# A change to a kernel

A Trainium2 kernel in Tile. Each change is traced through the code before it is run; then its result is given, and at the end why.

## The inputs

The reference program's inputs, by name, type and shape:

~~~text
L0_attn_a_x: float32 [4, 1024, 256]
L0_attn_a_W_dq: float32 [128, 256]
L0_attn_a_W_uq: float32 [256, 128]
L0_attn_a_W_dkv: float32 [128, 256]
L0_attn_a_W_uk: float32 [256, 128]
L0_attn_a_W_uv: float32 [256, 128]
L0_attn_a_W_o: float32 [256, 256]
L0_attn_b_conv_w: float32 [256, 4]
L0_attn_b_Wq: float32 [256, 128]
L0_attn_b_Wk: float32 [256, 128]
L0_attn_b_Wv: float32 [256, 256]
L0_attn_b_Wb: float32 [256, 4]
L0_attn_b_Wg: float32 [256, 256]
L0_attn_b_norm_w: float32 [64]
L0_attn_b_Wo: float32 [256, 256]
L0_ffn_wf: float32 [256, 256]
L0_ffn_uf: float32 [256, 256]
L0_ffn_bf: float32 [256]
L0_ffn_wi: float32 [256, 256]
L0_ffn_ui: float32 [256, 256]
L0_ffn_bi: float32 [256]
L0_ffn_wc: float32 [256, 256]
L0_ffn_uc: float32 [256, 256]
L0_ffn_bc: float32 [256]
L0_ffn_wo: float32 [256, 256]
L0_ffn_uo: float32 [256, 256]
L0_ffn_bo: float32 [256]
L0_ffn_in_c: float32 [256]
~~~

## The kernel

This version passes the check below. Parts that the changes do not touch are left out, as marked.

~~~python
import math
from contextlib import ExitStack
import concourse.bass as bass
import concourse.tile as tile
from concourse import mybir
from concourse.bass import ds
from concourse.masks import make_identity
from concourse._compat import with_exitstack
F32 = mybir.dt.float32
BF16 = mybir.dt.bfloat16
AF = mybir.ActivationFunctionType
ALU = mybir.AluOpType
AX = mybir.AxisListType
PSUM = bass.MemoryType.PSUM
P = 128
B, T, C = 4, 1024, 256
KC = C // P
TT = 32
NTL = T // TT
EPS = 1e-5
NEG = -1e30
NH, HS = 16, 16
QL = KVL = 128
H, DK, DV = 4, 32, 64
class Ctx:
    pass
def layer_norm_T(k, pool, psp, x, c0, c1, dst, off=None, tag="ps1"):
    nc = k.nc
    for g0 in range(c0, c1, 4):
        n = min(4, c1 - g0)
        stats = pool.tile([P, 4, 6], F32, tag="ln_stats", name="ln_stats")
        mv = pool.tile([P, 4, 2], F32, tag="ln_mv", name="ln_mv")
        rs = pool.tile([P, 4], F32, tag="ln_rs", name="ln_rs")
        for ci in range(n):
            nc.vector.bn_stats(stats[:, ci, :], x[:, g0 + ci, :])
            nc.vector.bn_aggr(mv[:, ci, :], stats[:, ci, :])
        nc.gpsimd.tensor_scalar(rs[:, :n], mv[:, :n, 1], EPS, None, ALU.add)
        nc.gpsimd.tensor_tensor(rs[:, :n], rs[:, :n], k.mhalf[:, 0:n], ALU.pow)
        for cp in range(n // 2):
            c = g0 + 2 * cp
            ps = psp.tile([P, KC, 2, P], F32, tag=tag, name="ln_ps")
            for ci in range(2):
                xn = pool.tile([P, C], F32, tag="ln_xn", name="ln_xn")
                i = 2 * cp + ci
                nc.vector.tensor_scalar(
                    xn, x[:, g0 + i, :], mv[:, i, 0:1], rs[:, i : i + 1], ALU.subtract, ALU.mult
                )
                for kc in range(KC):
                    o = ps[:, kc, ci, :]
                    if off is not None:
                        o = ps[:, kc].rearrange("p c t -> p (c t)").rearrange(
                            "p (b c t) -> p b c t", b=B, c=2
                        )[:, :, ci, :]
                    nc.tensor.transpose(o, xn[:, ds(kc * P, P)], k.ident)
            if off is None:
                nc.scalar.copy(dst[:, :, c : c + 2, :], ps)
            else:
                nc.scalar.copy(
                    dst[:, :, :, ds(off + c * TT, 2 * TT)],
                    ps.rearrange("p k c t -> p k (c t)").rearrange("p k (b t) -> p k b t", b=B),
                )
def attention(k, w, x):
# ... lines 63 to 256 stand in the diff
            yt = sm.tile([P, 4, 4, HS], F32, tag="yt", name="yt")
# ... lines 258 to 264 stand in the diff
                    nc.sync.dma_start(
# ... lines 266 to 331 stand in the diff
        big = es.enter_context(tc.tile_pool(name="f_big", bufs=2))
        sm = es.enter_context(tc.tile_pool(name="f_sm", bufs=3))
        pps = es.enter_context(tc.tile_pool(name="f_ps", bufs=8, space=PSUM))
        dr = es.enter_context(tc.tile_pool(name="f_dram", bufs=2, space=bass.MemoryType.DRAM))
        xnT = big.tile([P, KC, NTL, P], F32, tag="xnT", name="xnT", bufs=1)
        layer_norm_T(k, sm, pps, k.X, 0, NTL, xnT)
        cur = None
        for t in range(B):
            x = xnT.rearrange("p k c (b t) -> p k c b t", b=B)[:, :, :, t, :]
            new = big.tile([P, KC, T], F32, tag="c", name="c")
            for n in range(T // 512):
                cols, tiles = ds(n * 512, 512), ds(n * 16, 16)
                for m in range(KC):
                    act = []
                    for gate, fn in (("f", AF.Sigmoid), ("i", AF.Sigmoid), ("c", AF.Tanh)):
                        ps = pps.tile([P, 512], F32, tag="ps1", name="ps_gate")
                        for kc in range(KC):
                            nc.tensor.matmul(
                                ps, f["w" + gate][:, kc, ds(m * P, P)], x[:, kc, tiles, :],
                                start=kc == 0, stop=t == 0 and kc == KC - 1,
                            )
                        if t > 0:
                            for kc in range(KC):
                                nc.tensor.matmul(
                                    ps, f["u" + gate][:, kc, ds(m * P, P)], cur[:, kc, cols],
                                    start=False, stop=kc == KC - 1,
                                )
                        bias = f[("z" if t == 0 else "b") + gate]
                        a = sm.tile([P, 512], F32, tag="g" + gate, name="gate")
                        nc.scalar.activation(a, ps, fn, bias=bias[:, m : m + 1])
                        act.append(a)
                    nc.gpsimd.tensor_tensor(act[1], act[1], act[2], ALU.mult)
                    if t == 0:
                        nc.vector.scalar_tensor_tensor(
                            new[:, m, cols], act[0], f["in_c"][:, m : m + 1], act[1], ALU.mult, ALU.add
                        )
                    else:
                        nc.vector.tensor_tensor(act[0], act[0], cur[:, m, cols], ALU.mult)
                        nc.vector.tensor_tensor(new[:, m, cols], act[0], act[1], ALU.add)
            cur = new
        def extra(q):
            ps = pps.tile([P, C], F32, tag="ps1", name="ps_e")
            for kc in range(KC):
                nc.tensor.matmul(ps, cur[:, kc, ds(q * P, P)], f["uo"][:, kc, :], start=kc == 0, stop=kc == KC - 1)
            e = sm.tile([P, C], F32, tag="e", name="e")
            nc.vector.tensor_tensor(e, ps, f["bo"], ALU.add)
            d = dr.tile([P, C], F32, tag="ed", name="ed")
            nc.sync.dma_start(out=d, in_=e)
            e4 = sm.tile([P, 4, C], F32, tag="e4", name="e4")
            for b in range(B):
# ... lines 382 to 386 left out
        for c in range(NTL):
            if c % 4 == 0 and c // 4 + 2 < NTL // 4:
                es4.append(extra(c // 4 + 2))
            ps = pps.tile([P, C], F32, tag="ps1", name="ps_h")
            for kc in range(KC):
                nc.tensor.matmul(ps, xnT[:, kc, c], f["wo"][:, kc, :], start=kc == 0, stop=kc == KC - 1)
            h = sm.tile([P, C], F32, tag="h", name="h")
            nc.vector.tensor_tensor(h, ps, es4[c // 4][:, c % 4, :], ALU.add)
            nc.scalar.activation(h, h, AF.Tanh)
            xs = k.X[:, c, :]
            nc.gpsimd.tensor_tensor(xs, xs, h, ALU.add)
            if out is not None and c % 4 == 3:
                store(k, out, c // 4)
def store(k, out, q):
    for b in range(B):
        k.nc.sync.dma_start(
            out=out[b, ds(q * 4 * TT, 4 * TT), :].rearrange("(c t) d -> t c d", t=TT),
            in_=k.X[ds(b * TT, TT), ds(4 * q, 4), :],
        )
def delta_net(k, w):
    nc, tc = k.nc, k.tc
    GT = 8
    SUB = 7
    LAG = GT + SUB + 3
    W = TT + 1
    with ExitStack() as es:
        wp = es.enter_context(tc.tile_pool(name="d_w", bufs=1))
        hp = es.enter_context(tc.tile_pool(name="d_h", bufs=6))
        big = es.enter_context(tc.tile_pool(name="d_big", bufs=1))
        sm = es.enter_context(tc.tile_pool(name="d_sm", bufs=1))
        kp = es.enter_context(tc.tile_pool(name="d_keep", bufs=LAG))
        dr = es.enter_context(tc.tile_pool(name="d_dram", bufs=2, space=bass.MemoryType.DRAM))
        pps = es.enter_context(tc.tile_pool(name="d_ps", bufs=2, space=PSUM))
        pzu = es.enter_context(tc.tile_pool(name="d_psz", bufs=1, space=PSUM))
        poo = es.enter_context(tc.tile_pool(name="d_pso", bufs=1, space=PSUM))
        pq = es.enter_context(tc.tile_pool(name="d_ps4", bufs=1, space=PSUM))
        wa = wp.tile([P, KC, 2 * P + H], F32, name="wa")
        wv = wp.tile([P, KC, C], F32, name="wv")
        wg = wp.tile([P, KC, C], F32, name="wg")
        wo = wp.tile([P, KC, C], F32, name="wo")
        cw = wp.tile([P, KC, 4], F32, name="cw")
        normw = wp.tile([P, 1], F32, name="normw")
        for dst, n in (
            (cw, "conv_w"), (wa[:, :, 0:P], "Wk"), (wa[:, :, P : 2 * P], "Wq"),
            (wa[:, :, 2 * P :], "Wb"), (wv, "Wv"), (wg, "Wg"), (wo, "Wo"),
        ):
            nc.sync.dma_start(out=dst, in_=w[n].rearrange("(k p) m -> p k m", p=P))
        for i in range(2):
            nc.sync.dma_start(out=normw[ds(i * DV, DV), :], in_=w["norm_w"].unsqueeze(1))
        nc.vector.tensor_scalar(wo, wo, normw, None, ALU.mult)
        half = wp.tile([P, H], F32, name="half")
        nc.gpsimd.memset(half, 0.5)
        mp = wp.tile([P, B, TT], F32, name="mp")
        nc.gpsimd.memset(mp, 1.0)
        nc.gpsimd.affine_select(
            out=mp, in_=mp, compare_op=ALU.is_ge, fill=0.0, base=0,
            pattern=[[TT, B], [1, TT]], channel_multiplier=-1,
        )
        nc.gpsimd.affine_select(
            out=mp, in_=mp, compare_op=ALU.is_ge, fill=0.0, base=0,
            pattern=[[-TT, B], [0, TT]], channel_multiplier=1,
        )
        inv = [wp.tile([P, H, P], F32, name=f"inv{i}") for i in range(3)]
        for t in inv:
            nc.gpsimd.memset(t, 0.0)
        sbd = wp.tile([P, B, C], F32, name="sbd")
        nc.gpsimd.memset(sbd, 0.0)
        hist = wp.tile([P, KC, B, 3], F32, name="hist")
# ... lines 455 to 457 left out
        blocks = [Ctx() for _ in range(NTL // BT)]
        tiles = [Ctx() for _ in range(NTL)]
        groups = [Ctx() for _ in range(NTL // GT)]
        def stats(n, i):
            bl = blocks[n]
            c = n * BT + 2 * i
            st = sm.tile([P, 2, 6], F32, tag="stats", name="stats")
            bl.mv = sm.tile([P, 2, 2], F32, tag="mv", name="mv", bufs=2)
            for j in range(2):
                nc.vector.bn_stats(st[:, j, :], k.X[:, c + j, :])
                nc.vector.bn_aggr(bl.mv[:, j, :], st[:, j, :])
        def spread(n):
            bl = blocks[n]
            rs = bl.rs = sm.tile([P, 2, 2], F32, tag="rs", name="rs")
# ... lines 472 to 475 left out
        def norm(n, i):
# ... lines 477 to 482 left out
            for j in range(2):
                xn = sm.tile([P, C], F32, tag="xn", name="xn", bufs=2)
# ... lines 485 to 519 left out
        def project(dst, c, wt):
            for kc in range(KC):
                nc.tensor.matmul(dst, hT(c, kc), wt[:, kc, :], start=kc == 0, stop=kc == KC - 1)
# ... lines 523 to 547 left out
        def vals(c):
            r = tiles[c]
            pv = pps.tile([P, C], F32, tag="ps1", name="ps_v")
            project(pv, c, wv)
            r.v = sm.tile([P, C], F32, tag="v", name="v", bufs=2)
            nc.scalar.copy(r.v, pv)
        def turn(c):
            r = tiles[c]
            pt = pps.tile([P, 2, P], F32, tag="ps1", name="ps_T")
            nc.tensor.transpose(pt[:, 0, :], r.k, k.ident)
            nc.tensor.transpose(pt[:, 1, :], r.q[:, 0:P], k.ident)
            r.T = kp.tile([P, 2, P], F32, tag="T", name="T")
            nc.scalar.copy(r.T, pt)
        def products(c):
            r, g = tiles[c], groups[c // GT]
            r.ps = pq.tile([P, H, 512], F32, tag="ps4", name="ps_p")
            for h in range(H):
                rows = ds(DK * h, DK)
# ... lines 566 to 571 left out
            at = sm.tile([P, H, B, W], F32, tag="at", name="at")
# ... lines 573 to 592 left out
        def substitution(g):
            m = g.m
            g.c = sm.tile([P, 2, TT], F32, tag="gc", name="gc")
            diag = m.rearrange("p j i -> p (j i)")[:, ds(0, TT, step=W + 1)]
# ... lines 597 to 605 left out
            def finish(c0, n):
                cols = m[:, :, ds(c0, n)]
# ... lines 608 to 610 left out
                nc.gpsimd.affine_select(
                    out=cols, in_=cols, compare_op=ALU.is_ge, fill=0.0, base=c0,
                    pattern=[[-1, TT], [1, n]], channel_multiplier=0,
# ... lines 614 to 630 left out
            g.d = dr.tile([GT, B, H, TT, TT], F32, tag="md", name="md")
# ... lines 632 to 655 left out
        def from_state(t):
# ... lines 657 to 662 left out
            for a, dst in ((0, pz), (1, r.po)):
                for b in range(B):
                    cols = ds(b * TT, TT)
                    nc.tensor.matmul(
                        dst[cols, :], r.T[:, a, cols], sbd[:, b, :], start=True, stop=a == 0,
                        skip_group_check=a == 1,
# ... lines 669 to 673 left out
        def solve(t):
            r = tiles[t]
            pu = pzu.tile([P, C], F32, tag="zu", name="ps_u")
            for h in range(H):
                cols = ds(h * DV, DV)
                nc.tensor.matmul(pu[:, cols], r.inv[:, h, :], r.z[:, cols], start=True, stop=True)
            r.u = sm.tile([P, C], F32, tag="u", name="u")
            nc.scalar.copy(r.u, pu)
        def state(t):
            r = tiles[t]
            if t == NTL - 1:
                return
            pd = pq.tile([P, B, 512], F32, tag="ps4", name="ps_d")
            for b in range(B):
                rows = ds(b * TT, TT)
                nc.tensor.matmul(pd[:, b, 0:C], r.k[rows, :], r.u[rows, :], start=True, stop=True)
            for h in range(H):
                rows, cols = ds(DK * h, DK), ds(DV * h, DV)
                nc.vector.tensor_tensor(
                    sbd[rows, :, cols], sbd[rows, :, cols], pd[rows, :, cols], ALU.add
                )
        def gate(t):
            r = tiles[t]
            pg = pps.tile([P, C], F32, tag="ps1", name="ps_g")
            project(pg, t, wg)
            r.gs = sm.tile([P, C], F32, tag="gs", name="gs", bufs=2)
            nc.scalar.activation(r.gs, pg, AF.Silu)
        def within(t):
            r = tiles[t]
            for h in range(H):
                cols = ds(h * DV, DV)
                nc.tensor.matmul(
                    r.po[:, cols], r.pm[:, h, :], r.u[:, cols], start=t == 0, stop=True,
                    skip_group_check=True,
                )
            r.osq = sm.tile([P, H, DV], F32, tag="osq", name="osq")
            nc.scalar.activation(r.osq.rearrange("p h d -> p (h d)"), r.po, AF.Square)
        def scale(t):
            r = tiles[t]
            r.og = sm.tile([P, H, DV], F32, tag="og", name="og", bufs=2)
            nc.vector.tensor_tensor(r.og.rearrange("p h d -> p (h d)"), r.po, r.gs, ALU.mult)
            ms = sm.tile([P, H], F32, tag="ms", name="ms")
            nc.vector.tensor_reduce(ms, r.osq, AX.X, ALU.add)
            nc.gpsimd.tensor_scalar(ms, ms, 1.0 / DV, None, ALU.mult)
            nc.gpsimd.tensor_tensor(ms, ms, r.nq, ALU.add)
            nc.gpsimd.tensor_tensor(ms, ms, k.mhalf[:, 0:H], ALU.pow)
            nc.gpsimd.tensor_tensor(r.og, r.og, ms.unsqueeze(2).broadcast_to([P, H, DV]), ALU.mult)
        def turn_out(t):
            r = tiles[t]
            pt = pps.tile([P, KC, P], F32, tag="ps1", name="ps_oT")
            for kc in range(KC):
                nc.tensor.transpose(pt[:, kc, :], r.og[:, ds(2 * kc, 2), :], k.ident)
            r.oT = sm.tile([P, KC, P], F32, tag="oT", name="oT")
            nc.scalar.copy(r.oT, pt)
        def result(t):
            r = tiles[t]
            pf = pps.tile([P, C], F32, tag="ps1", name="ps_f")
            for kc in range(KC):
                nc.tensor.matmul(pf, r.oT[:, kc, :], wo[:, kc, :], start=kc == 0, stop=kc == KC - 1)
            f = sm.tile([P, C], F32, tag="f", name="f", bufs=2)
            nc.scalar.copy(f, pf)
            xs = k.X[:, t, :]
            nc.gpsimd.tensor_tensor(xs, xs, f, ALU.add)
        with tc.manual_schedule():
            for i in range(2):
                stats(0, i)
# ... lines 740 to 746 left out
            stats(1, 0)
            for s in range(NTL + LAG + 1):
                c = s if s < NTL else None
                c1 = s - 1 if 0 <= s - 1 < NTL else None
                t = s - LAG if 0 <= s - LAG < NTL else None
                t1 = s - LAG - 1 if 0 <= s - LAG - 1 < NTL else None
                tn = s - LAG + 1 if 0 <= s - LAG + 1 < NTL else None
# ... lines 754 to 758 left out
                if tn is not None:
                    place(tn)
                if t is not None:
# ... lines 762 to 764 left out
                if c1 is not None:
                    turn(c1)
# ... lines 767 to 770 left out
                if t is not None:
                    solve(t)
                if c is not None:
                    keys(c)
                if t is not None:
                    state(t)
                if t1 is not None:
                    turn_out(t1)
                if normed:
                    norm(n, i)
                if t is not None:
                    within(t)
                    scale(t)
                if c is not None:
                    vals(c)
                if tn is not None:
                    gate(tn)
                if convolved:
                    conv(n, i - 2)
                substitute(s, 1)
                if normed and i == 0:
                    stats(n, 1)
                if i == 1 and n + 1 < len(blocks):
                    stats(n + 1, 0)
                if c1 is not None:
                    products(c1)
                    masked(c1)
                if t1 is not None:
                    result(t1)
                if normed:
                    norm_T(n, i)
                if convolved:
                    silu(n, i - 2)
@with_exitstack
def model_kernel(ctx, tc, w, out):
    nc = tc.nc
    k = Ctx()
    k.nc, k.tc = nc, tc
    const = ctx.enter_context(tc.tile_pool(name="const", bufs=1))
    k.X = const.tile([P, NTL, C], F32, name="X")
    k.ident = const.tile([P, P], F32, name="ident")
# ... lines 812 to 829 stand in the diff
            for m in range(KC):
                for kc in range(KC):
                    nc.tensor.matmul(
                        ps[:, m : m + 1], f["u" + g][:, kc, ds(m * P, P)], f["in_c"][:, kc : kc + 1],
                        start=kc == 0, stop=kc == KC - 1,
# ... lines 835 to 842 stand in the diff
_INS = [
    ("x", "L0_attn_a_x", False),
    ("W_dq", "L0_attn_a_W_dq", False),
    ("W_dqT", "L0_attn_a_W_dq", True),
    ("W_uq", "L0_attn_a_W_uq", False),
    ("W_dkvT", "L0_attn_a_W_dkv", True),
    ("W_uk", "L0_attn_a_W_uk", False),
    ("W_uv", "L0_attn_a_W_uv", False),
    ("W_oT", "L0_attn_a_W_o", True),
    ("conv_w", "L0_attn_b_conv_w", False),
    ("Wq", "L0_attn_b_Wq", False),
    ("Wk", "L0_attn_b_Wk", False),
    ("Wv", "L0_attn_b_Wv", False),
    ("Wb", "L0_attn_b_Wb", False),
    ("Wg", "L0_attn_b_Wg", False),
    ("norm_w", "L0_attn_b_norm_w", False),
    ("Wo", "L0_attn_b_Wo", False),
    ("wfT", "L0_ffn_wf", True),
    ("ufT", "L0_ffn_uf", True),
    ("bf", "L0_ffn_bf", False),
    ("wiT", "L0_ffn_wi", True),
    ("uiT", "L0_ffn_ui", True),
    ("bi", "L0_ffn_bi", False),
    ("wcT", "L0_ffn_wc", True),
    ("ucT", "L0_ffn_uc", True),
    ("bc", "L0_ffn_bc", False),
    ("woT", "L0_ffn_wo", True),
    ("uoT", "L0_ffn_uo", True),
    ("bo", "L0_ffn_bo", False),
    ("in_c", "L0_ffn_in_c", False),
]
def kernel(**inputs):
    import numpy as _np
# ... lines 876 to 881 left out
    for name, of, transposed in _INS:
        a = _np.asarray(inputs[of])
        a = _np.ascontiguousarray(a.T if transposed else a)
        arrays[f"in_{name}_dram"] = a
        args[name] = nc.dram_tensor(
            f"in_{name}_dram", a.shape, _mybir.dt.from_np(a.dtype), kind="ExternalInput"
        ).ap()
    out = nc.dram_tensor("out_0_dram", (B, T, C), F32, kind="ExternalOutput").ap()
# ... lines 890 to 893 left out
~~~

## The check

Each version is built for the chip and then run in the instruction-level simulator with its race detector on. The run must end, and the outputs must be finite and agree with the reference within bounds. A version can fail by a data race, a semaphore race, a deadlock, NaN or inf, wrong values, a read of memory that it has not written, or a refusal by the build. The simulator fills memory that was never written with NaN and refuses most reads of bytes that still belong to an earlier tile. Tile gives a tile its slot at its first write; tiles of one tag take their slots in the order in which the code first writes them, while other ready work may be reordered; a deadlock over slots is found when the kernel is built.

## Change 1, to the kernel above

~~~diff
--- before.py
+++ after.py
@@ -63,194 +63,258 @@
     nc, tc = k.nc, k.tc
     NT = T // P
     NG = NH // 4
-    ROW = 16
+    NU = B * NG
+    ROW = HS
+    STEPS = [
+        (3, 0, 512, 0, 0), (2, 0, 384, 0, 1), (1, 0, 256, 0, 2), (0, 0, 128, 0, 3),
+        (4, 0, 512, 1, 0), (5, 0, 512, 1, 1), (6, 0, 512, 1, 2), (7, 0, 512, 1, 3),
+        (7, 512, 512, 1, 4), (6, 512, 384, 1, 5), (5, 512, 256, 1, 6), (4, 512, 128, 1, 7),
+    ]
     with ExitStack() as es:
         wp = es.enter_context(tc.tile_pool(name="a_w", bufs=1))
-        big = es.enter_context(tc.tile_pool(name="a_big", bufs=2))
+        big = es.enter_context(tc.tile_pool(name="a_big", bufs=1))
         sm = es.enter_context(tc.tile_pool(name="a_sm", bufs=2))
-        pms = es.enter_context(tc.tile_pool(name="a_psm", bufs=1, space=PSUM))
+        dr = es.enter_context(tc.tile_pool(name="a_dram", bufs=2, space=bass.MemoryType.DRAM))
         pys = es.enter_context(tc.tile_pool(name="a_psy", bufs=1, space=PSUM))
-        pss = es.enter_context(tc.tile_pool(name="a_pss", bufs=6, space=PSUM))
-        xa = wp.tile([P, B, NT, C], F32, name="xa")
-        for b in range(B):
+        pss = es.enter_context(tc.tile_pool(name="a_pss", bufs=7, space=PSUM))
+        batches = [Ctx() for _ in range(B)]
+        units = [Ctx() for _ in range(NU)]
+        for i, u in enumerate(units):
+            u.b, u.g = divmod(i, NG)
+        def load(b):
+            bt = batches[b]
+            bt.xa = big.tile([P, NT, C], F32, tag="xa", name="xa", bufs=3)
             for q in range(2):
-                eng = nc.sync if q == 0 else nc.scalar
-                eng.dma_start(
-                    out=xa[:, b, ds(4 * q, 4), :],
+                nc.sync.dma_start(
+                    out=bt.xa[:, ds(4 * q, 4), :],
                     in_=x[b, ds(q * 512, 512), :].rearrange("(n p) d -> p n d", p=P),
                 )
+        load(0)
         wdqT = wp.tile([P, KC, QL], F32, name="wdqT")
         wdkvT = wp.tile([P, KC, KVL], F32, name="wdkvT")
-        nc.sync.dma_start(out=wdqT, in_=w["W_dqT"].rearrange("(k p) m -> p k m", p=P))
-        nc.sync.dma_start(out=wdkvT, in_=w["W_dkvT"].rearrange("(k p) m -> p k m", p=P))
-        wq = wp.tile([P, NG, 4, 32], F32, name="wq")
-        wk = wp.tile([P, NG, 4, 32], F32, name="wk")
+        nc.scalar.dma_start(out=wdkvT, in_=w["W_dkvT"].rearrange("(k p) m -> p k m", p=P))
+        nc.scalar.dma_start(out=wdqT, in_=w["W_dqT"].rearrange("(k p) m -> p k m", p=P))
+        wq = wp.tile([P, C], F32, name="wq")
+        wk = wp.tile([P, C], F32, name="wk")
         ve = wp.tile([P, C], F32, name="ve")
-        nc.gpsimd.memset(wq, 0.0)
-        nc.gpsimd.memset(wk, 0.0)
-        kb = wp.tile([P, 1], F32, name="kb")
-        nc.gpsimd.memset(kb, 0.0)
-        for j in range(4):
-            nc.gpsimd.affine_select(
-                out=kb, in_=kb, compare_op=ALU.not_equal, fill=-1.0, base=-(32 * j + ROW),
-                pattern=[[0, 1]], channel_multiplier=1,
-            )
         mask = wp.tile([P, 512], F32, name="mask")
         nc.gpsimd.memset(mask, 0.0)
         nc.gpsimd.affine_select(
             out=mask[:, 384:], in_=mask[:, 384:], compare_op=ALU.is_ge, fill=NEG, base=0,
             pattern=[[-1, P]], channel_multiplier=1,
         )
-        identb = wp.tile([P, P], BF16, name="identb")
-        nc.vector.tensor_copy(identb, k.ident)
-        mb = wp.tile([P, P], BF16, name="mb")
-        mx = [wp.tile([P, 4, 4, 32], F32, name=f"mx{i}") for i in range(2)]
-        for t in mx:
-            nc.gpsimd.memset(t, 0.0)
+        kbuf = [wp.tile([P, T], F32, name=f"k{i}") for i in range(3)]
+        qbuf = [wp.tile([P, T], F32, name=f"q{i}") for i in range(3)]
         vb = [wp.tile([P, NT, NH, 32], F32, name=f"vb{i}") for i in range(2)]
         for t in vb:
             nc.gpsimd.memset(t, 0.0)
             nc.gpsimd.memset(t[:, :, :, ROW : ROW + 1], 1.0)
-        with tc.tile_pool(name="a_prep", bufs=1) as pp:
-            wdq = pp.tile([P, C], F32, name="wdq")
-            wuq = pp.tile([P, KC, QL], F32, name="wuq")
-            wuk = pp.tile([P, KC, KVL], F32, name="wuk")
-            wuv = pp.tile([P, KC, KVL], F32, name="wuv")
-            woT = pp.tile([P, KC, C], F32, name="woT")
-            nc.scalar.dma_start(out=wdq, in_=w["W_dq"])
-            for t, n in ((wuq, "W_uq"), (wuk, "W_uk"), (wuv, "W_uv"), (woT, "W_oT")):
-                nc.scalar.dma_start(out=t, in_=w[n].rearrange("(k p) m -> p k m", p=P))
-            mf = pp.tile([P, P], F32, name="mf")
-            nc.gpsimd.memset(mf, 0.0)
-            nc.gpsimd.affine_select(
-                out=mf, in_=mf, compare_op=ALU.is_ge, fill=NEG, base=0,
-                pattern=[[1, P]], channel_multiplier=-1,
-            )
-            nc.vector.tensor_copy(mb, mf)
-            ps = pss.tile([P, KC, P], F32, tag="s", name="ps_wq")
+        prep = sm.tile([P, 4, 512], F32, tag="p", name="prep", bufs=3).rearrange("p j t -> p (j t)")
+        wdq = prep[:, 0:C]
+        wuq, wuk, wuv = (
+            prep[:, ds((1 + i) * C, C)].rearrange("p (k m) -> p k m", k=KC) for i in range(3)
+        )
+        woT = prep[:, ds(4 * C, KC * C)].rearrange("p (k m) -> p k m", k=KC)
+        p1 = prep[:, ds(6 * C, KVL)]
+        neg = sm.tile([P, 4, 512], F32, tag="p", name="neg", bufs=3).rearrange("p j t -> p (j t)")
+        neg = neg[0:4, 0:T]
+        for t, n in ((wuq, "W_uq"), (wuk, "W_uk")):
+            nc.scalar.dma_start(out=t, in_=w[n].rearrange("(k p) m -> p k m", p=P))
+        nc.scalar.dma_start(out=wdq, in_=w["W_dq"])
+        for t, n in ((wuv, "W_uv"), (woT, "W_oT")):
+            nc.scalar.dma_start(out=t, in_=w[n].rearrange("(k p) m -> p k m", p=P))
+        nc.vector.memset(neg, -1.0)
+        for t in kbuf:
+            nc.sync.dma_start(out=t[ds(ROW, 4, step=32), :], in_=neg)
+        ps = pss.tile([P, KC, P], F32, tag="s", name="ps_wq")
+        for kc in range(KC):
+            nc.tensor.transpose(ps[:, kc, :], wuq[:, kc, :], k.ident)
+        nc.scalar.activation(wq, ps.rearrange("p k m -> p (k m)"), AF.Copy, scale=1.0 / math.sqrt(HS))
+        ps = pss.tile([P, KVL], F32, tag="s", name="ps_p1")
+        for kc in range(KC):
+            nc.tensor.matmul(ps, wuq[:, kc, :], wuk[:, kc, :], start=kc == 0, stop=kc == KC - 1)
+        nc.vector.tensor_copy(p1, ps)
+        ps = pss.tile([P, C], F32, tag="s", name="ps_ke")
+        nc.tensor.matmul(ps, p1, wdq, start=True, stop=True)
+        nc.vector.tensor_copy(wk, ps)
+        ps = pss.tile([P, C], F32, tag="s", name="ps_ve")
+        for kc in range(KC):
+            nc.tensor.matmul(ps, wuv[:, kc, :], woT[:, kc, :], start=kc == 0, stop=kc == KC - 1)
+        nc.vector.tensor_copy(ve, ps)
+        def stats(b, c):
+            bt = batches[b]
+            st = sm.tile([P, 2, 6], F32, tag="stats", name="stats")
+            mv = sm.tile([P, 2, 2], F32, tag="mv", name="mv")
+            rs = sm.tile([P, 2], F32, tag="rs", name="rs")
+            for i in range(2):
+                nc.vector.bn_stats(st[:, i, :], bt.xa[:, c + i, :])
+                nc.vector.bn_aggr(mv[:, i, :], st[:, i, :])
+            nc.gpsimd.tensor_scalar(rs, mv[:, :, 1], EPS, None, ALU.add)
+            nc.gpsimd.tensor_tensor(rs, rs, k.mhalf[:, 0:2], ALU.pow)
+            bt.xn = []
+            for i in range(2):
+                xn = sm.tile([P, C], F32, tag="xn", name="xn")
+                nc.gpsimd.tensor_scalar(
+                    xn, bt.xa[:, c + i, :], mv[:, i, 0:1], rs[:, i : i + 1], ALU.subtract, ALU.mult
+                )
+                bt.xn.append(xn)
+        def turn(b, c):
+            bt = batches[b]
+            if c == 0:
+                bt.xnT = big.tile([P, KC, NT, P], F32, tag="xnT", name="xnT")
+            ps = pss.tile([P, KC, 2, P], F32, tag="s", name="ps_ln")
+            for i in range(2):
+                for kc in range(KC):
+                    nc.tensor.transpose(ps[:, kc, i, :], bt.xn[i][:, ds(kc * P, P)], k.ident)
+            nc.scalar.copy(bt.xnT[:, :, ds(c, 2), :], ps)
+        def latent(b, n, name, wt):
+            bt = batches[b]
+            if n == 0:
+                setattr(bt, name, big.tile([P, T], F32, tag=name, name=name))
+            ps = pss.tile([P, 512], F32, tag="s", name="ps_lat")
             for kc in range(KC):
-                nc.tensor.transpose(ps[:, kc, :], wuq[:, kc, :], k.ident)
-            nc.scalar.activation(
-                wq[:, :, :, 0:HS], ps.rearrange("p k (g j d) -> p (k g) j d", j=4, d=HS),
-                AF.Copy, scale=1.0 / math.sqrt(HS),
-            )
-            p1 = pp.tile([P, KVL], F32, name="p1")
-            ps = pss.tile([P, KVL], F32, tag="s", name="ps_p1")
-            for kc in range(KC):
-                nc.tensor.matmul(ps, wuq[:, kc, :], wuk[:, kc, :], start=kc == 0, stop=kc == KC - 1)
-            nc.vector.tensor_copy(p1, ps)
-            ps = pss.tile([P, C], F32, tag="s", name="ps_ke")
-            nc.tensor.matmul(ps, p1, wdq, start=True, stop=True)
-            nc.vector.tensor_copy(
-                wk[:, :, :, 0:HS], ps.rearrange("p (g j d) -> p g j d", j=4, d=HS)
-            )
-            ps = pss.tile([P, C], F32, tag="s", name="ps_ve")
-            for kc in range(KC):
-                nc.tensor.matmul(ps, wuv[:, kc, :], woT[:, kc, :], start=kc == 0, stop=kc == KC - 1)
-            nc.vector.tensor_copy(ve, ps)
-        lat = {}
-        def latents(b):
-            xnT = big.tile([P, KC, NT, P], F32, tag="xnT", name="xnT", bufs=1)
-            qd = big.tile([P, T], F32, tag="qd", name="qd")
-            ckv = big.tile([P, T], F32, tag="ckv", name="ckv")
-            lat[b] = qd, ckv
-            v = vb[b % 2]
-            def project(n, dst, wt):
-                ps = pms.tile([P, 512], F32, tag="m", name="ps_lat")
-                for kc in range(KC):
-                    nc.tensor.matmul(
-                        ps, wt[:, kc, :], xnT[:, kc, ds(4 * n, 4), :].rearrange("p n t -> p (n t)"),
-                        start=kc == 0, stop=kc == KC - 1,
+                nc.tensor.matmul(
+                    ps, wt[:, kc, :], bt.xnT[:, kc, ds(4 * n, 4), :].rearrange("p n t -> p (n t)"),
+                    start=kc == 0, stop=kc == KC - 1,
+                )
+            nc.scalar.copy(getattr(bt, name)[:, ds(n * 512, 512)], ps)
+        def vals(b, j):
+            bt = batches[b]
+            ps = pss.tile([P, 2, C], F32, tag="s", name="ps_v")
+            for i in range(2):
+                nc.tensor.matmul(ps[:, i, :], bt.ckv[:, ds((j + i) * P, P)], ve, start=True, stop=True)
+            nc.scalar.copy(
+                vb[b % 2][:, ds(j, 2), :, 0:HS], ps.rearrange("p n (h d) -> p n h d", d=HS)
+            )
+        def feature(b, mc, n, name, wt, src):
+            bt = batches[b]
+            if mc == n == 0:
+                setattr(bt, name, big.tile([P, KC, T], F32, tag=name, name=name))
+            ps = pss.tile([P, 512], F32, tag="s", name="ps_f")
+            nc.tensor.matmul(
+                ps, wt[:, ds(mc * P, P)], getattr(bt, src)[:, ds(n * 512, 512)], start=True, stop=True
+            )
+            nc.scalar.copy(getattr(bt, name)[:, mc, ds(n * 512, 512)], ps)
+        def heads(i):
+            u = units[i]
+            bt = batches[u.b]
+            u.k, u.q = kbuf[i % 3], qbuf[i % 3]
+            for dst, src in ((u.k, bt.kall), (u.q, bt.qall)):
+                for j in range(4):
+                    nc.sync.dma_start(
+                        out=dst[ds(32 * j, HS), :],
+                        in_=src[ds(64 * (u.g % 2) + HS * j, HS), u.g // 2, :],
                     )
-                nc.scalar.copy(dst[:, ds(n * 512, 512)], ps)
-            def values_of(j):
-                ps = pms.tile([P, 2, C], F32, tag="m", name="ps_v")
-                for i in range(2):
-                    nc.tensor.matmul(ps[:, i, :], ckv[:, ds((j + i) * P, P)], ve, start=True, stop=True)
-                nc.scalar.copy(
-                    v[:, ds(j, 2), :, 0:HS], ps.rearrange("p n (h d) -> p n h d", d=HS)
-                )
+        def of_batch(b):
             out = []
             for n in range(2):
-                for i in range(0, 4, 2):
-                    c = 4 * n + i
-                    out.append(lambda c=c: layer_norm_T(k, sm, pms, xa[:, b], c, c + 2, xnT, tag="m"))
-                out.append(lambda n=n: project(n, ckv, wdkvT))
-                out.append(lambda n=n: project(n, qd, wdqT))
-                for j in range(4 * n, 4 * n + 4, 2):
-                    out.append(lambda j=j: values_of(j))
+                for c in (4 * n, 4 * n + 2):
+                    out.append(lambda c=c: stats(b, c))
+                    out.append(lambda c=c: turn(b, c))
+            for n in range(2):
+                out.append(lambda n=n: latent(b, n, "ckv", wdkvT))
+                out.append(lambda n=n: latent(b, n, "qd", wdqT))
+            for mc in range(KC):
+                for n in range(2):
+                    out.append(lambda mc=mc, n=n: feature(b, mc, n, "kall", wk, "ckv"))
+                    out.append(lambda mc=mc, n=n: feature(b, mc, n, "qall", wq, "qd"))
+            for j in range(0, NT, 2):
+                out.append(lambda j=j: vals(b, j))
             return out
-        units = [Ctx() for _ in range(B * NG)]
-        for i, u in enumerate(units):
-            u.b, u.g = divmod(i, NG)
-        def features(u):
-            u.k = big.tile([P, T], F32, tag="k", name="k", bufs=3)
-            u.q = big.tile([P, T], F32, tag="q", name="q")
-            qd, ckv = lat[u.b]
-            def make(dst, wt, src, n):
-                ps = pms.tile([P, 512], F32, tag="m", name="ps_qk")
-                nc.tensor.matmul(
-                    ps, wt[:, u.g].rearrange("p j r -> p (j r)"), src[:, ds(n * 512, 512)],
-                    start=True, stop=True,
-                )
-                if dst is u.k:
-                    nc.scalar.activation(dst[:, ds(n * 512, 512)], ps, AF.Identity, bias=kb)
-                else:
-                    nc.scalar.copy(dst[:, ds(n * 512, 512)], ps)
-            return [
-                lambda a=a, n=n: make(*a, n) for n in range(2) for a in ((u.k, wk, ckv), (u.q, wq, qd))
-            ]
-        def greatest(u):
-            u.qa = big.tile([P, T], F32, tag="qa", name="qa")
-            for qt in range(NT):
-                m = mx[qt // 4]
-                wd = (qt + 1) * P
-                m0 = None
-                for c in range(0, wd, 512):
-                    n = min(512, wd - c)
-                    last = c + n == wd
-                    if not last:
-                        m0 = sm.tile([P, 4], F32, tag="m0", name="m0")
-                    for j in range(4):
-                        rows = ds(32 * j, 32)
-                        ps = pss.tile([P, 512], F32, tag="s", name="ps_s")
+        def rows(j, n=HS):
+            return ds(32 * j, n)
+        def quad(i, s):
+            first = units[i + 1] if i + 1 < NU else None
+            second = units[i] if i >= 0 else None
+            qt, c0, n, half, kt = STEPS[s]
+            if second is not None:
+                p = sm.tile([P, 4, 512], F32, tag="p", name="p", bufs=3)
+                second.p[s] = p
+                q0 = 512 - n
+            if first is not None and s == 0:
+                first.m = sm.tile([P, 2, 4, 4], F32, tag="m", name="m")
+                first.m0 = sm.tile([P, 4, 4], F32, tag="m0", name="m0")
+            kinds = []
+            if first is None or second is None:
+                kinds.append([(first is not None, j) for j in range(4)])
+            else:
+                kinds += [[(False, 2), (True, 0), (False, 3), (True, 1)]]
+                kinds += [[(False, 0), (True, 2), (False, 1), (True, 3)]]
+            def make(kind):
+                tiles = []
+                for one, j in kind:
+                    ps = pss.tile([P, 512], F32, tag="s", name="ps_s1" if one else "ps_s2")
+                    tiles.append(ps)
+                    if one:
                         nc.tensor.matmul(
-                            ps[:, :n], u.q[rows, ds(qt * P, P)], u.k[rows, ds(c, n)], start=True, stop=True
+                            ps[:, :n], first.q[rows(j), ds(qt * P, P)], first.k[rows(j), ds(c0, n)],
+                            start=True, stop=True,
                         )
-                        if last:
-                            junk = sm.tile([P, 512], BF16, tag="junk", name="junk")
-                            nc.vector.tensor_tensor_reduce(
-                                out=junk[:, :n], in0=ps[:, :n], in1=mask[:, 512 - n :], scale=1.0,
-                                scalar=-3e38 if m0 is None else m0[:, j : j + 1], op0=ALU.add,
-                                op1=ALU.max, accum_out=m[:, qt % 4, j, ROW : ROW + 1],
-                            )
-                        else:
-                            nc.vector.tensor_reduce(m0[:, j : j + 1], ps[:, :n], AX.X, ALU.max)
-                    if last and qt % 4 == 3:
-                        pt = pms.tile([P, 512], F32, tag="m", name="ps_mx")
-                        for i in range(4):
-                            nc.tensor.transpose(
-                                pt[:, ds(i * P, P)], m[:, i].rearrange("p j r -> p (j r)"), k.ident
-                            )
-                        cols = ds(qt // 4 * 512, 512)
-                        nc.vector.tensor_tensor(u.qa[:, cols], pt, u.q[:, cols], ALU.add)
-                    yield
-        waiting = []
-        def values(u, half, kt, p, q0, y):
+                    else:
+                        nc.tensor.matmul(
+                            ps[:, :n], second.k[rows(j, HS + 1), ds(kt * P, P)],
+                            second.q[rows(j, HS + 1), ds(half * 512 + q0, n)], start=True, stop=True,
+                        )
+                for (one, j), ps in zip(kind, tiles):
+                    if not one:
+                        nc.scalar.activation(p[:, j, q0:], ps[:, :n], AF.Exp)
+                        continue
+                    if c0 + n == (qt + 1) * P:
+                        junk = sm.tile([P, 512], BF16, tag="junk", name="junk")
+                        nc.vector.tensor_tensor_reduce(
+                            out=junk[:, :n], in0=ps[:, :n], in1=mask[:, 512 - n :], scale=1.0,
+                            scalar=-3e38 if qt < 4 else first.m0[:, j, qt - 4 : qt - 3],
+                            op0=ALU.add, op1=ALU.max, accum_out=first.m[:, qt // 4, j, qt % 4 : qt % 4 + 1],
+                        )
+                    else:
+                        nc.vector.tensor_reduce(
+                            first.m0[:, j, qt - 4 : qt - 3], ps[:, :n], AX.X, ALU.max
+                        )
+            make(kinds[0])
+            yield
+            for kind in kinds[1:]:
+                make(kind)
+            if second is not None and kt >= 4 * half:
+                d = p[:, :, ds(q0, P)]
+                nc.gpsimd.affine_select(
+                    out=d, in_=d, compare_op=ALU.is_ge, fill=0.0, base=0,
+                    pattern=[[0, 4], [1, P]], channel_multiplier=-1,
+                )
+            yield
+        def greatest(i, half):
+            u = units[i]
+            ps = pss.tile([16, P], F32, tag="s", name="ps_m")
+            nc.tensor.transpose(ps, u.m[:, half].rearrange("p j q -> p (j q)"), k.ident)
+            mT = sm.tile([16, P], F32, tag="mT", name="mT")
+            nc.scalar.copy(mT, ps)
+            d = dr.tile([16, P], F32, tag="md", name="md")
+            nc.sync.dma_start(out=d, in_=mT)
+            nc.sync.dma_start(
+                out=u.q[ds(ROW, 4, step=32), ds(half * 512, 512)],
+                in_=d.rearrange("(j q) t -> j (q t)", j=4),
+            )
+        def values(i, s):
+            u = units[i]
+            _, _, n, half, kt = STEPS[s]
+            q0 = 512 - n
             last = kt == 4 * half + 3
+            if kt == 0:
+                u.y = pys.tile([P, 512], F32, tag="y", name="ps_y")
             for j in range(4):
                 nc.tensor.matmul(
-                    y[ds(32 * j, 32), q0:], vb[u.b % 2][:, kt, 4 * u.g + j, :], p[:, j, q0:],
+                    u.y[ds(32 * j, 32), q0:], vb[u.b % 2][:, kt, 4 * u.g + j, :], u.p[s][:, j, q0:],
                     start=kt == 0, stop=last,
                 )
-            if not last:
-                return
-            ys = sm.tile([P, 512], F32, tag="ys", name="ys")
-            nc.scalar.copy(ys, y)
-            pt = pms.tile([P, 4, 4, 32], F32, tag="m", name="ps_yT")
-            for i in range(4):
+            if last:
+                u.ys = sm.tile([P, 512], F32, tag="ys", name="ys")
+                nc.scalar.copy(u.ys, u.y)
+        def weighed(i, half):
+            u = units[i]
+            xa = batches[u.b].xa
+            pt = pss.tile([P, 4, 4, 32], F32, tag="s", name="ps_yT")
+            for n in range(4):
                 nc.tensor.transpose(
-                    pt[:, i].rearrange("p j r -> p (j r)"), ys[:, ds(i * P, P)], k.ident
+                    pt[:, n].rearrange("p j r -> p (j r)"), u.ys[:, ds(n * P, P)], k.ident
                 )
             rec = sm.tile([P, 4, 4], F32, tag="rec", name="rec")
             nc.vector.reciprocal(rec, pt[:, :, :, ROW])
@@ -258,7 +322,7 @@
             nc.vector.tensor_tensor(
                 yt, pt[:, :, :, 0:HS], rec.unsqueeze(3).broadcast_to([P, 4, 4, HS]), ALU.mult
             )
-            xs = xa[:, u.b, ds(4 * half, 4), ds(u.g * 4 * HS, 4 * HS)]
+            xs = xa[:, ds(4 * half, 4), ds(u.g * 4 * HS, 4 * HS)]
             nc.gpsimd.tensor_tensor(xs, xs, yt.rearrange("p n j d -> p n (j d)"), ALU.add)
             if u.g == NG - 1:
                 for i in range(P // TT):
@@ -266,66 +330,55 @@
                         out=k.X[ds(u.b * TT, TT), ds(16 * half, 16), :].rearrange(
                             "p (n i) d -> p n i d", i=P // TT
                         )[:, :, i, :],
-                        in_=xa[ds(i * TT, TT), u.b, ds(4 * half, 4), :],
+                        in_=xa[ds(i * TT, TT), ds(4 * half, 4), :],
                     )
-        def attend(u):
-            for half in range(2):
-                y = None
-                for kt in range(4 * half + 4):
-                    q0 = max(0, kt * P - half * 512)
-                    n = 512 - q0
-                    p = sm.tile([P, 4, 512], F32, tag="p", name="p", bufs=3)
-                    diag = kt >= 4 * half
-                    tiles = []
-                    for j in range(4):
-                        ps = pss.tile([P, 512], F32, tag="s", name="ps_sT")
-                        if diag:
-                            nc.tensor.matmul(ps[:, :P], identb, mb, start=True, stop=True)
-                        tiles.append(ps)
-                    for j, ps in enumerate(tiles):
-                        rows = ds(32 * j, 32)
-                        nc.tensor.matmul(
-                            ps[:, :n], u.k[rows, ds(kt * P, P)], u.qa[rows, ds(half * 512 + q0, n)],
-                            start=not diag, stop=True, skip_group_check=diag,
-                        )
-                        nc.scalar.activation(p[:, j, q0:], ps[:, :n], AF.Exp)
-                    if len(waiting) == 2:
-                        values(*waiting.pop(0))
-                    if y is None:
-                        y = pys.tile([P, 512], F32, tag="y", name="ps_y")
-                    waiting.append((u, half, kt, p, q0, y))
-                    yield
-        STEPS = 12
-        for f in latents(0) + features(units[0]) + features(units[1]):
-            f()
-        for _ in greatest(units[0]):
-            pass
-        lats = []
-        for i, u in enumerate(units):
-            back = []
-            if u.g == 0 and u.b + 1 < B:
-                lats = latents(u.b + 1)
-                back += lats[: len(lats) // 2]
-            if u.g == 1 and u.b + 1 < B:
-                back += lats[len(lats) // 2 :]
-            if i + 2 < len(units):
-                back += features(units[i + 2])
-            runs = [attend(u)]
-            if i + 1 < len(units):
-                runs.insert(0, greatest(units[i + 1]))
-            done = 0
-            for step in range(STEPS):
-                for r in runs:
-                    next(r)
-                upto = len(back) * (step + 1) // STEPS
-                for f in back[done:upto]:
-                    f()
-                done = upto
-            for r in runs:
-                for _ in r:
-                    pass
-        while waiting:
-            values(*waiting.pop(0))
+        LAG = 2
+        with tc.manual_schedule():
+            now = of_batch(0)
+            for f in now[:16]:
+                f()
+            for b in range(1, 3):
+                load(b)
+            heads(0)
+            heads(1)
+            rest = now[16:]
+            for i in range(-1, NU):
+                if i >= 0 and i % NG == 0 and i // NG + 1 < B:
+                    rest += of_batch(i // NG + 1)
+                left = NG - 1 - i % NG if i >= 0 else 1
+                share = -(-len(rest) // left) if left > 0 else len(rest)
+                places = [[] for _ in range(24)]
+                for a, f in enumerate(rest[:share]):
+                    places[2 + a * 21 // max(share, 1)].append(f)
+                rest = rest[share:]
+                if i + 1 < NU:
+                    places[10].append(lambda i=i: greatest(i + 1, 0))
+                if 0 <= i < NU - 2:
+                    places[18 if i % NG == 2 else 4].append(lambda i=i: heads(i + 2))
+                if i >= 0:
+                    units[i].p = {}
+                    places[0].insert(0, lambda i=i: greatest(i, 1))
+                    places[13].insert(0, lambda i=i: weighed(i, 0))
+                if i >= 1:
+                    places[5].insert(0, lambda i=i: weighed(i - 1, 1))
+                for s in range(12):
+                    run = quad(i, s)
+                    next(run)
+                    for f in places[2 * s]:
+                        f()
+                    at = i * 12 + s - LAG
+                    if at >= 0:
+                        values(*divmod(at, 12))
+                    next(run)
+                    for f in places[2 * s + 1]:
+                        f()
+                if i == 1:
+                    k.load_ffn()
+                if i == NG:
+                    load(B - 1)
+            for at in range(NU * 12 - LAG, NU * 12):
+                values(*divmod(at, 12))
+            weighed(NU - 1, 1)
 def ffn(k, f, out=None):
     nc, tc = k.nc, k.tc
     with ExitStack() as es:
@@ -812,18 +865,23 @@
     make_identity(nc, k.ident)
     k.mhalf = const.tile([P, 8], F32, name="mhalf")
     nc.gpsimd.memset(k.mhalf, -0.5)
-    attention(k, w, w["x"])
     fw = ctx.enter_context(tc.tile_pool(name="ffn_w", bufs=1))
     f = {}
     for g in "fico":
         for a in "wu":
-            t = fw.tile([P, KC, C], F32, name=f"ffn_{a}{g}")
-            nc.sync.dma_start(out=t, in_=w[f"{a}{g}T"].rearrange("(k p) m -> p k m", p=P))
-            f[a + g] = t
+            f[a + g] = fw.tile([P, KC, C], F32, name=f"ffn_{a}{g}")
     for n in ("bf", "bi", "bc", "in_c"):
-        t = fw.tile([P, KC], F32, name=f"ffn_{n}")
-        nc.sync.dma_start(out=t, in_=w[n].rearrange("(k p) -> p k", p=P))
-        f[n] = t
+        f[n] = fw.tile([P, KC], F32, name=f"ffn_{n}")
+    f["bo"] = fw.tile([P, C], F32, name="ffn_bo")
+    def load_ffn():
+        for g in "fico":
+            for a in "wu":
+                nc.sync.dma_start(out=f[a + g], in_=w[f"{a}{g}T"].rearrange("(k p) m -> p k m", p=P))
+        for n in ("bf", "bi", "bc", "in_c"):
+            nc.sync.dma_start(out=f[n], in_=w[n].rearrange("(k p) -> p k", p=P))
+        nc.sync.dma_start(out=f["bo"], in_=w["bo"].partition_broadcast(P))
+    k.load_ffn = load_ffn
+    attention(k, w, w["x"])
     with tc.tile_pool(name="ffn_z", bufs=1, space=PSUM) as zp:
         for g in "fic":
             ps = zp.tile([P, KC], F32, tag="z", name="ps_z0")
@@ -835,8 +893,6 @@
                     )
             f["z" + g] = fw.tile([P, KC], F32, name=f"ffn_z{g}")
             nc.vector.tensor_tensor(f["z" + g], ps, f["b" + g], ALU.add)
-    f["bo"] = fw.tile([P, C], F32, name="ffn_bo")
-    nc.sync.dma_start(out=f["bo"], in_=w["bo"].partition_broadcast(P))
     ffn(k, f)
     delta_net(k, w)
     ffn(k, f, out)
~~~

### Trace

1. Hunks in diff order.
 - `attention` set-up: `xa` moves from `wp` to `big` (3 slots, one tile per batch); PSUM pool `a_psm` goes, `a_pss` grows from 6 to 7; DRAM pool `a_dram` is new; `wq`/`wk` lose head padding; fixed `kbuf`, `qbuf` (3 each); `prep` and `neg` borrow tag `p`.
 - New or rewritten closures `stats`, `turn`, `latent`, `vals`, `feature`, `heads`, `quad`, `greatest`, `values`, `weighed`.
 - `weighed`: indices of `xa` lose the batch axis.
 - Driver loop under `tc.manual_schedule()`, `LAG = 2`, 24 `places` per unit.
 - `model_kernel`: FFN weight tiles are named before attention and loaded by `k.load_ffn` at `i == 1`.

2. Space, as the total is near the limit. const: 32768 + 512 + 32 = 33312. `ffn_w`: 8×2048 + 4×32 + 1024 + 3×32 = 17632. `a_w`: 5×1024 + 2048 + 6×4096 + 2×16384 = 64512. `a_big`: 3×8192 + 8192 + 2×4096 + 2×8192 = 57344. `a_sm`: p 24576, stats 128, mv 64, rs 64, xn 2048, m 256, m0 128, junk 2048, mT 1024, ys 4096, rec 128, yt 2048 = 36608. Sum 209408 bytes. The Trainium skill's SBUF page gives about 208 KiB usable, so about 3,400 bytes remain. PSUM: 1 + 7 = 8 banks, each tile at most 2 KiB (`[P, KC, 2, P]` is 2048 bytes). It fits.

3. `STEPS` in the first pass. `c0 + n == (qt + 1) * P`: (3,0,512), (2,0,384), (1,0,256), (0,0,128) all meet it, so `m[:, 0, j, 0..3]` is filled at s=0..3. For qt 4..7 with c0=0, 512 is not 640..1024, so `m0[:, j, 0..3]` is filled; then (7,512,512)=1024, (6,512,384)=896, 768, 640 finish with `m0` as start value. `mask[:, 512 - n :]` always ends in the triangular 128 columns. Second pass: q0 = 512−n gives 0,128,256,384 for half 0 and 0×5,128,256,384 for half 1, matching kt·128−512·half. Right.

4. Prepared weights. `wq` column kc·128+m is channel c of W_uq, scaled; `feature` gives rows of chunk mc. Unit g, head j: channels 64g+16j, that is chunk g//2, row 64(g%2)+16j, as `heads` reads. The views in `prep` end at 1536+128=1664 of 2048 and do not overlap.

5. Is row 16 of each quadrant written before the second pass reads `rows(j, HS + 1)`? `neg` is memset on 4 partitions × 1024 and DMAd to `t[ds(ROW, 4, step=32), :]`: rows 16, 48, 80, 112 of each `kbuf`. `heads` writes only `ds(32 * j, HS)`, so −1 persists. For q, `greatest` transposes `u.m[:, half]` to 16 rows (j q), sends them to DRAM and back as j × (q t) into the same rows: query half·512+q·128+t. Half 0 comes at place 10 of the previous pass, half 1 at place 0 of s=0; half 1 is first read at s=4. Rows 17..31 are never read. The DMA steps partitions in dim 0 only, as the SBUF page requires of engine operands and the DMA page of DMAs.

6. The causal mask now comes after Exp. `affine_select` keeps t−p ≥ 0 on `p[:, :, ds(q0, P)]`, p being the key partition: correct. The question is overflow, since the row maximum excludes the masked keys. An excess over 88 would be needed for inf, and the fill replaces those entries before `values`. Only the unseen input scale could matter.

7. Work lists by hand. `of_batch` has 8+4+8+4 = 24 items. `now[:16]` covers LN, latents and features of chunk 0; `heads(0)`, `heads(1)` need only chunk 0. At i=−1, left=1, share=8: chunk 1 and vals, at places 2..20. `heads(2)` at i=0 finds chunk 1. For batch 1: i=0 LN, i=1 latents and chunk 0, i=2 chunk 1 and vals, i=3 none. `heads(4)` at i=2 place 18 reads chunk 0 of i=1; `heads(6)` at i=4 reads chunk 1. At i=12 and later the list is empty.

8. Single-slot tiles. The new `kall` is first written at i=1, a=4: place 2+84//8=12; the old one's last reader `heads(3)` is at i=1 place 4. New `ckv` at i=1 place 2; old `vals` ended at i=−1. `xnT` and `qd` are likewise done. `vb[0]` for batch 2 is written at i=6; batch 0's last `values` is at i=4, s=1. `load(3)` follows i=4, and `xa` of batch 0 was last read by `weighed(3, 1)` at i=4 place 5.

9. Can slots of `p` deadlock? p(s) is first written in `make(kinds[0])` of step s; it needs p(s−3), whose `values` is emitted in step s−1. Three slots suffice. `prep` and `neg` are finished before their slots come round. `m`: m(i+1) needs m(i−1), read last by `greatest(i-1, 1)` in unit i−1. Every release precedes the waiting write in code, so in manual order there is no cycle. `pss` has at most four tiles unread out of 7.

10. `kbuf[i % 3]`: during unit i, buffers i and i+1 are read and i+2 is written by `heads`; its former user i−1 ended with the previous unit. The race candidate closes in code order, with Tile's dependencies ordering the DMA behind the matmuls.

11. `values` and `weighed`: half 0 ends (s=3) at step 5, `weighed(i, 0)` is place 13, step 6. Half 1 ends at unit i+1, step 1, `weighed(i, 1)` at place 5, step 2. `y` starts with q0=0 at kt=0, covering all columns; the four j write distinct quadrants of the bank, which the PSUM page calls independent. The copy to `ys` frees it before the next kt=0. The tail runs 190 and 191, then `weighed(15, 1)`.

12. Operands. Contractions of 16 and 17 rows start at 32j on both sides, so row tiles agree, and each writes its own bank. Concurrent banks differ until a read frees them. `gpsimd.tensor_scalar` uses SBUF only. In `quad` with `second` None, `p` and `q0` are never reached; with `first` None, one list of four and two yields.

13. FFN loads: `k.load_ffn` is set before `attention`; all weights, biases and `bo` are written at i=1, before `zp` and `ffn` read them under the same names.

14. Weighing: no fault is found. The riskiest new access is the second pass's read of q row 16, closed by `greatest(i, 1)` at `places[0]` and `greatest(i + 1, 0)` at `places[10]`. Remaining doubt lies in the roughly 3,400 bytes of space and unusual contraction sizes. The forecast is a pass.

Verdict before the run: it passes the check (chance of passing: 80 in 100).

### Result

The version produced NaN or inf.

~~~text
NonfiniteError: dt.float32@ps_s2_501_set:[[512, 128], [1, 512]]_acted has 240 nonfinite elements, 0.3662109375%
~~~

## Trying a fix

Step 6 names the fault. `AF.Exp` on `ps_s2` precedes the causal fill, so a masked key above the causal maximum by over 88 overflows. The 240 nonfinite elements are 0.3662109375% of 128 x 512. A bound before Exp on the diagonal columns keeps the later fill.

~~~diff
--- before.py
+++ after.py
@@ -258,4 +258,6 @@
                 for (one, j), ps in zip(kind, tiles):
                     if not one:
+                        if kt >= 4 * half:
+                            nc.vector.tensor_scalar(ps[:, :P], ps[:, :P], 80.0, None, ALU.min)
                         nc.scalar.activation(p[:, j, q0:], ps[:, :n], AF.Exp)
                         continue
~~~

Allowed scores are at most about 0 after the maximum is subtracted, so the bound of 80 leaves them alone; masked ones give at most about 5.5e34, finite, and `affine_select` zeroes them. No tile is added, so the roughly 3,400 spare bytes stay. The in-place PSUM write is fp32 and Tile orders it between matmul and Exp. A second fault behind the first, in later phases, is the main risk. Chance of passing: 87 in 100.

The patched version passed the check.

The run confirms the patch: no activation was reported nonfinite and the whole version passed, though it was not run on a chip. It does not show how far the scores exceeded 88. The patch removes the overflow that the message reports. By the code the entries that `values` reads are the same with it and without it: allowed scores pass below the bound, and `fill=0.0` replaces the masked ones either way. It therefore quiets the check and mends no output. It keeps `affine_select` and the new schedule, and gives up the direct step from matmul to Exp: each diagonal tile takes a VectorE instruction between them, 32 per unit. No other printed Exp needs the bound.

## Why change 1 failed

The deciding rule is fp32 range, from arithmetic, joined to the check's failure by NaN or inf, which the message shows applied to an intermediate. Before the change, `nc.tensor.matmul(ps[:, :P], identb, mb, start=True, stop=True)` put `NEG` under the diagonal scores ahead of Exp, so forbidden entries gave 0. On a chip the `fill=0.0` would, by the code, replace those entries before `values` reads them, so likely only the checker objects; this was not run.

The trace in hindsight. Step 6 found the right place and then set it aside because "the fill replaces those entries before `values`". That was the wrong test: the check as printed lists NaN or inf as a failure without limiting it to the outputs, and the Exp output is written before `affine_select` runs.

The unseen input scale, which step 6 named in its last sentence, was a live risk. Step 14 left it out, ranking the bytes and contraction sizes as the remaining doubt, and forecast a pass.

The byte sums of step 2 and the slot count of step 9 hold on recount. The patched version leaves both as they were.

To carry over. When a causal mask moves from before Exp to after it, check whether the subtracted maximum covers the masked entries; if not, their exponentials can overflow, and where they do, a check on intermediates fails even if a later select discards them.
